# Reordering of the first sweep's side work: the pad wait on SP, the down-weight splitting on ACT, and the per-batch x normalisation step on DVE

A Trainium2 kernel in raw Bass, reviewed for correctness before it was run.

## The reference

~~~python
import numpy as np
import jax
import jax.numpy as jnp
def _softmax(x, axis=-1):
    return jax.nn.softmax(x, axis=axis)
def _gelu(x):
    return jax.nn.gelu(x, approximate=True)
def _silu(x):
    return jax.nn.silu(x)
def _sigmoid(x):
    return jax.nn.sigmoid(x)
def _layernorm(x, axis=-1, eps=1e-05):
    m = jnp.mean(x, axis=axis, keepdims=True)
    v = jnp.var(x, axis=axis, keepdims=True)
    return (x - m) / jnp.sqrt(v + eps)
def _scatter_add(tgt, idx, src, axis=0):
    return tgt.at[idx].add(src)
def _segment_sum(src, seg, n):
    return jax.ops.segment_sum(src, seg, n)
kernel_name = 'mk_xattn_ffn_d1_seqx_r4_d671fd'
def setup_inputs(seed: int=0):
    np.random.seed(seed)
    _w = jnp.asarray
    def _rec_inputs():
        import jax
        import jax.numpy as jnp
        _rk = jax.random.key(seed)
        x = -0.000125 + 0.9999 * jax.random.normal(jax.random.fold_in(_rk, 1), (64, 128, 512), jnp.float32)
        _lenS = 128 - jax.random.randint(jax.random.fold_in(_rk, 7), (64,), 0, max(1, 128 // 4) + 1, jnp.int32)
        _lenS2 = 128 - jax.random.randint(jax.random.fold_in(_rk, 8), (64,), 0, max(1, 128 // 4) + 1, jnp.int32)
        _ctx_2048P = jax.random.normal(jax.random.fold_in(_rk, 11), (64, 16, 512), jnp.float32)
        _ctx_2048c = jax.random.dirichlet(jax.random.fold_in(_rk, 511), 0.3 * jnp.ones((16,), jnp.float32), (64, 128))
        _ctx_2048t = jnp.einsum('bsk,bkd->bsd', _ctx_2048c, _ctx_2048P)
        _ctx_2048t = _ctx_2048t * jax.lax.rsqrt(jnp.mean(jnp.square(_ctx_2048t)) + 1e-12) * 0.953939
        ctx_2048 = -0.000514642 + 1.00011 * (_ctx_2048t + 0.3 * jax.random.normal(jax.random.fold_in(_rk, 611), (64, 128, 512), jnp.float32))
        _validS = jnp.arange(128)[None, :] < _lenS[:, None]
        _validS2 = jnp.arange(128)[None, :] < _lenS2[:, None]
        _causal = jnp.tril(jnp.ones((128, 128), dtype=bool))
        mask_BxS2_bk0 = jnp.logical_not(jnp.broadcast_to(_validS2[:, :], (64, 128)))
        return (x, ctx_2048, mask_BxS2_bk0)
    x, ctx_2048, mask_BxS2_bk0 = _rec_inputs()
    def _L0_xattn_setup():
        import jax, jax.numpy as jnp
        import numpy as np
        key = jax.random.key(seed)
        k1, k2, k3 = jax.random.split(key, 3)
        B, S, D, M = (8, 512, 512, 128)
        hidden_states = jax.random.normal(k1, (B, S, D), dtype=jnp.float32)
        memory_tokens = jax.random.normal(k2, (B, M, D), dtype=jnp.float32)
        memory_mask = jax.random.randint(k3, (B, M), 0, 2).astype(jnp.bool_)
        return {'hidden_states': hidden_states, 'memory_tokens': memory_tokens, 'memory_mask': memory_mask}
    _L0_xattn_all = _L0_xattn_setup()
    _L0_xattn_in = {k: v for k, v in _L0_xattn_all.items() if k in ()}
    del _L0_xattn_all
    def _L0_ffn_setup():
        import jax, jax.numpy as jnp
        import numpy as np
        B, S, H = (4, 512, 512)
        E = 8
        F = H // E
        TOPK = 2
        LORA_R = 16
        LORA_SCALE = 1.0
        key = jax.random.key(seed)
        ks = jax.random.split(key, 7)
        x = jax.random.normal(ks[0], (B, S, H), dtype=jnp.float32)
        G = jax.random.normal(ks[1], (H, E), dtype=jnp.float32)
        gate_w = jax.random.normal(ks[2], (E, F, H), dtype=jnp.float32) * np.float32(np.sqrt(2.0 / H))
        up_w = jax.random.normal(ks[3], (E, F, H), dtype=jnp.float32) * np.float32(np.sqrt(2.0 / H))
        down_w = jax.random.normal(ks[4], (E, H, F), dtype=jnp.float32) * np.float32(np.sqrt(2.0 / F))
        lora_A = jax.random.normal(ks[5], (E, LORA_R, H), dtype=jnp.float32) * np.float32(np.sqrt(2.0 / H))
        lora_B = jax.random.normal(ks[6], (E, H, LORA_R), dtype=jnp.float32) * np.float32(np.sqrt(2.0 / LORA_R))
        return {'x': x, 'G': G, 'gate_w': gate_w, 'up_w': up_w, 'down_w': down_w, 'lora_A': lora_A, 'lora_B': lora_B}
    _L0_ffn_all = _L0_ffn_setup()
    _L0_ffn_in = {k: v for k, v in _L0_ffn_all.items() if k in ('G', 'gate_w', 'up_w', 'down_w', 'lora_A', 'lora_B')}
    del _L0_ffn_all
    return {'x': x, 'ctx_2048': ctx_2048, 'mask_BxS2_bk0': mask_BxS2_bk0, 'L0_ffn_G': _L0_ffn_in['G'], 'L0_ffn_gate_w': _L0_ffn_in['gate_w'], 'L0_ffn_up_w': _L0_ffn_in['up_w'], 'L0_ffn_down_w': _L0_ffn_in['down_w'], 'L0_ffn_lora_A': _L0_ffn_in['lora_A'], 'L0_ffn_lora_B': _L0_ffn_in['lora_B']}
def reference(x, ctx_2048, mask_BxS2_bk0, L0_ffn_G, L0_ffn_gate_w, L0_ffn_up_w, L0_ffn_down_w, L0_ffn_lora_A, L0_ffn_lora_B):
    import jax
    import jax.numpy as jnp
    def _L0_xattn_ref(hidden_states, memory_tokens, memory_mask):
        import jax, jax.numpy as jnp
        import numpy as np
        B, S, D = hidden_states.shape
        scale = 1.0 / jnp.sqrt(jnp.asarray(D, hidden_states.dtype))
        scores = jnp.einsum('bsd,bmd->bsm', hidden_states, memory_tokens) * scale
        neg_inf = jnp.asarray(-1e+30, scores.dtype)
        scores = jnp.where(memory_mask[:, None, :], scores, neg_inf)
        attn = jax.nn.softmax(scores, axis=-1)
        readout = jnp.einsum('bsm,bmd->bsd', attn, memory_tokens)
        valid_b = jnp.any(memory_mask, axis=-1)
        out = jnp.where(valid_b[:, None, None], readout, jnp.zeros_like(readout))
        return out
    def _L0_ffn_ref(x, G, gate_w, up_w, down_w, lora_A, lora_B):
        import jax, jax.numpy as jnp
        import numpy as np
        B, S, H = (4, 512, 512)
        E = 8
        F = H // E
        TOPK = 2
        LORA_R = 16
        LORA_SCALE = 1.0
        scores = jax.nn.softmax(jnp.einsum('bsh,he->bse', x, G), axis=-1)
        value, indices = jax.lax.top_k(scores, TOPK)
        onehot = jax.nn.one_hot(indices, E, dtype=value.dtype)
        w = jnp.einsum('bsk,bske->bse', value, onehot)
        gate = jax.nn.silu(jnp.einsum('bsh,efh->bsef', x, gate_w))
        up = jnp.einsum('bsh,efh->bsef', x, up_w)
        gated = gate * up
        out = jnp.einsum('bsef,bse,ehf->bsh', gated, w, down_w)
        lr = jnp.einsum('bsh,erh->bser', x, lora_A)
        out = out + LORA_SCALE * jnp.einsum('bser,bse,ehr->bsh', lr, w, lora_B)
        return out
    x = x + _L0_xattn_ref(_layernorm(x, axis=-1), ctx_2048, mask_BxS2_bk0)
    x = x + _L0_ffn_ref(_layernorm(x, axis=-1), L0_ffn_G, L0_ffn_gate_w, L0_ffn_up_w, L0_ffn_down_w, L0_ffn_lora_A, L0_ffn_lora_B)
    return x
_drawn_inputs = setup_inputs
def setup_inputs(seed=0):
    import zlib
    import numpy as np
    out = dict(_drawn_inputs(seed))
    spreads = {}
    factors = {}
    for name, (base, spread) in spreads.items():
        noise = np.random.default_rng([zlib.crc32(name.encode()), seed]).standard_normal(out[name].shape)
        drawn = base * np.exp(spread * noise) if base else spread * noise
        out[name] = jnp.asarray(drawn.astype(out[name].dtype))
    for name, factor in factors.items():
        out[name] = (out[name] * factor).astype(out[name].dtype)
    return out
~~~

## The kernel before

This version passed the check below.

Parts that the change does not touch are left out, as marked.

~~~python
from contextlib import ExitStack
import numpy as np
import concourse.bass as bass
from concourse import mybir
F32 = mybir.dt.float32
F32R = mybir.dt.float32r
BF16 = mybir.dt.bfloat16
I32 = mybir.dt.int32
U32 = mybir.dt.uint32
U8 = mybir.dt.uint8
ALU = mybir.AluOpType
ACT = mybir.ActivationFunctionType
AX = mybir.AxisListType
B, S, D = 64, 128, 512
P = 128
KD = D // P
E, FE, R = 8, 64, 16
TOK = B * S
EPS = 1e-5
BIG = 1e30
SCALE = 1.0 / np.sqrt(float(D))
TB = 4
NB = B // TB
EP = E - 1
REGION = TOK + 2 * P
PADS = [REGION * e + P for e in range(EP)]
FIRST = [at + P for at in PADS]
NOWHERE = EP * REGION
ROWS = NOWHERE + P
XW, SHIFT, RSTD, W1, ROW1, W2, ROW2, TOKEN = 520, 512, 513, 514, 515, 516, 517, 518
ZW = D + XW
NQ = TOK // P + EP - 1
GU = 2 * FE + R
WE = KD * GU
Q = FE // 2
KG = 3 * Q
assert 2 * R == Q
BA = 11
KA = TB * BA - (EP - 1)
COVER = TB * BA + 2 * EP
KEPT = 64
GB, EB = 4, 3
assert E <= 1 << EB
GROUPS = [range(at, min(at + GB, hi)) for lo, hi in ((0, KA), (KA, NQ)) for at in range(lo, hi, GB)]
EARLY_GROUPS = -(-KA // GB)
assert COVER <= NQ
GP = 32
SEG = 3 * E
SWEEP = B + 2
WARM = 44, 12
SUMS_AT = sorted([*range(TB * 2 + 3, B, TB), B - 6, B - 2])
assert len(SUMS_AT) == 2 * E
TICKS = 2 * NQ + 3
TALLY, EARLY_TABLE = TB * BA + 4, TB * BA + 10
RANKED, SHARED, PACE, TABLE, SKIP = 1, 5, 3, 27, 34
RX, RC, RE = 11, 6, 16
assert RC % 2 == 0
CG, CT = D, D + E
CW = CT + KD * (S + E)
RO, RS = 9, 12
RI = RO + RS
IDENT, BEFORE, BASE, ROW0, LAST0, IOTA, NEXT, PART, SIGN, LOW, IDS, STRIPS, PACK = np.cumsum(
    [0, P, P, 2 * E, 2 * E, 2 * E, E, SEG, 1, 1, 1, TB, 2 * E]).tolist()
NCONST = PACK + len(GROUPS)
def xattn_moe(nc, x, cc, mask, wg, dn, g, consts, out):
    with ExitStack() as stack:
        def sb_of(held, name, shape, dt=F32):
            return held.enter_context(nc.sbuf_tensor(name, [P] + shape, dt))
        def sb(name, shape, dt=F32):
            return sb_of(stack, name, shape, dt)
        def sem(name):
            return stack.enter_context(nc.semaphore(name))
        def bank(name):
            return stack.enter_context(nc.psum_tensor(name, [P, 512], F32))
        bank0, bank1, bank2, bank3 = (bank(f"bank{i}") for i in range(4))
        rd_ps = [stack.enter_context(nc.psum_tensor(f"rd{i}", [P, 1024], F32)) for i in range(2)]
        RD, RG = 256, 768
        xT_ps, sc_ps, pT_ps, rt_ps = bank0, bank1, bank2, bank3
        GMEAN, TABLES, OVER, PROD, STRIP = 128, (64, 256), 448, 0, 128
# ... lines 80 to 98 left out
        Z = 16
# ... lines 100 to 133 left out
        x1_rows = nc.dram_tensor("x1_rows", (ROWS, XW), F32).ap()
        z_rows = nc.dram_tensor("z_rows", (ROWS, ZW), F32).ap()
# ... lines 136 to 139 left out
        mask_loaded = sem("mask_loaded")
        set_up, ones_set, pad_set, before_ready = sem("set_up"), sem("ones_set"), sem("pad_set"), sem("before_ready")
        st1_done, mv1_ready, early_step, norm_step, xn_ready = map(sem, ("st1_done", "mv1_ready", "early_step", "norm_step", "xn_ready"))
        x_stats, x1_stats, moment, x_scale_ready, x_norm_ready = map(sem, ("x_stats", "x1_stats", "moment", "x_scale_ready", "x_norm_ready"))
        xT_done, xnT_ready, scores_done = map(sem, ("xT_done", "xnT_ready", "scores_done"))
        any_ready, valid_done, valid_ready, bias_ready = map(sem, ("any_ready", "valid_done", "valid_ready", "bias_ready"))
        masked_ready, prob_ready, rinv_ready = map(sem, ("masked_ready", "prob_ready", "rinv_ready"))
        pT_done, pT_ready, readout_done, x1_ready = map(sem, ("pT_done", "pT_ready", "readout_done", "x1_ready"))
        avg_set, mean_done, mean_ready, g_centred = map(sem, ("avg_set", "mean_done", "mean_ready", "g_centred"))
        strips_done, strips_ready, prod_done, prod_ready, part_ready = map(
            sem, ("strips_done", "strips_ready", "prod_done", "prod_ready", "part_ready"))
        after_set = sem("after_set")
        top_ready, which_ready, pair_ready, gap_step, turn_step, lexp_ready, hot_ready = map(
            sem, ("top_ready", "which_ready", "pair_ready", "gap_step", "turn_step", "lexp_ready", "hot_ready"))
        lsum_ready, linv_ready, count_done, place_ready, row_ready, token_ready, weight_ready = map(
            sem, ("lsum_ready", "linv_ready", "count_done", "place_ready", "row_ready", "token_ready", "weight_ready"))
        x1_scattered = [sem(f"x1_scattered{i}") for i in range(RE // TB)]
        total_done, tab_set, tab_step, table_ready, tabT_done, tabT_ready = map(
            sem, ("total_done", "tab_set", "tab_step", "table_ready", "tabT_done", "tabT_ready"))
        lanes_done, skip_ready = sem("lanes_done"), sem("skip_ready")
        padded = [sem(f"padded{k}") for k in range(2)]
        row_loaded = [sem(f"row_loaded{i}") for i in range(RI)]
        row_left = [sem(f"row_left{i}") for i in range(RI)]
        h_ready, hT_done, hT_ready, gu_done, th_ready, t1_ready, gg_ready, ggT_done, hi_ready, lo_ready, again, y_done, z_ready = map(
            sem, ("h_ready", "hT_done", "hT_ready", "gu_done", "th_ready", "t1_ready", "gg_ready", "ggT_done", "hi_ready", "lo_ready",
                  "again", "y_done", "z_ready"))
        MOMENTS = 6
        def dn_part(i):
            return (dn_a, dn_b)[i % 2][:, i // 2, 0:D]
        def left(q, ring):
            return 16 * (q // ring)
        def all_left(n, slot, ring):
            return 16 * len(range(slot, n, ring))
        early = [(0, 1), (1, 2), (2, TB), (TB, TB + 2), (TB + 2, 2 * TB)]
        def early_group(n):
            return next(i for i, (lo, hi) in enumerate(early) if n < hi)
        def read_ahead(t):
            return {0: [], 1: [4, 5], 2: [6, 7], 3: [8, 9]}.get(t, [t + 6] if t + 6 < B else [])
        def in_sweep(t, stage):
            return 0 <= t - stage < B
        def blocks_of(i):
            return ((0, KA), (KA, NQ))[i]
        def groups_of(i):
            return ((0, EARLY_GROUPS), (EARLY_GROUPS, len(GROUPS)))[i]
        def in_tick(t, stage):
            return t - stage if 0 <= t - stage < 2 * NQ else None
        block = stack.enter_context(nc.Block())
        @block.sync
        def _(sp):
            def load_x(n):
                if n >= RX:
                    sp.wait_ge(x1_ready, n - RX + 1)
                sp.dma_start(x_sb[:, n % RX, 0:D], x[n]).then_inc(x_loaded[n % RX], 16)
            def load_cc(n):
                if n >= RC:
                    sp.wait_ge(readout_done, n - RC + 1)
                sp.dma_start(cc_sb[:, n % RC, :], cc[n]).then_inc(cc_loaded[n % RC], 16)
            load_x(0)
            load_x(1)
            load_x(2)
            load_cc(0)
            load_x(3)
            load_x(4)
            load_cc(1)
            load_x(5)
            load_cc(2)
            load_x(6)
            load_cc(3)
            load_x(7)
            load_x(8)
            load_cc(4)
            load_x(9)
            load_x(10)
            load_cc(5)
            sp.wait_ge(pad_set, 2)
            for n in range(5, B):
                if n + 1 < B:
                    load_cc(n + 1)
                if n + 6 < B:
                    load_x(n + 6)
                if n % 6 == 1 and (n - 7) // 6 in range(E):
                    e = (n - 7) // 6
                    sp.dma_start(wg_sb[:, e, :], wg[:, e, :]).then_inc(wg_loaded, 16)
                if n % 6 == 4 and (n - 10) // 6 in range(E):
                    at = (PADS + [NOWHERE])[(n - 10) // 6]
                    sp.dma_start(x1_rows[at:at + P, :], pad[:, D:ZW]).then_inc(padded[0], 16)
                if n + 6 in SUMS_AT:
                    i = SUMS_AT.index(n + 6)
                    sp.dma_start(dn_part(i).bitcast(F32), dn[:, i % 2, i // 2, :]).then_inc(dn_loaded, 16)
            def load_block(q):
                k, at = divmod(q, NQ)
                first = sp.value_load(first_row[KEPT:KEPT + 1, k, at:at + 1], min_val=0, max_val=ROWS - P)
                if q >= RI:
                    sp.wait_ge(row_left[q % RI], left(q, RI))
                if k == 0:
                    sp.dma_start(rows_of(q)[:, D:ZW], x1_rows[bass.ds(first, P), :]).then_inc(row_loaded[q % RI], 16)
                else:
                    sp.dma_start(rows_of(q), z_rows[bass.ds(first, P), :]).then_inc(row_loaded[q % RI], 16)
            def scattered(batches):
                for i in range(RE // TB):
                    sp.wait_ge(x1_scattered[i], all_left(batches, i, RE // TB) * TB)
            def blocks_left(n):
                for i in range(RI):
                    sp.wait_ge(row_left[i], all_left(n, i, RI))
            sp.wait_ge(tabT_ready, 1)
            sp.wait_ge(padded[0], 16 * E)
            scattered(BA)
            for q in range(2 * NQ):
                if q == RO:
                    for row in PADS + [NOWHERE]:
                        sp.dma_start(z_rows[row:row + P, :], pad[:]).then_inc(padded[1], 16)
                    sp.wait_ge(x1_ready, B)
                    sp.wait_ge(dn_ready, 2 * E)
                if q == KA:
                    sp.wait_ge(tabT_ready, 2)
                    scattered(NB)
                if q == NQ:
                    blocks_left(COVER)
                    sp.wait_ge(padded[1], 16 * E)
                if q == NQ + KA:
                    blocks_left(NQ)
                load_block(q)
            blocks_left(2 * NQ)
        @block.tensor
        def _(pe):
            def turn_x(n):
                pe.wait_ge(xn_ready, n + 1)
                if n >= 1:
                    pe.wait_ge(xnT_ready, n)
                for k in range(KD):
                    mm = pe.transpose(xT_ps[:, k * P:(k + 1) * P], xn[:, n % 2, k * P:(k + 1) * P], ident)
                mm.then_inc(xT_done, 1)
            def by_feature(n, k, width):
                at = CT + k * (S + E)
                return cc_sb[:, n % RC, at:at + width]
            def scores(n):
                pe.wait_ge(xnT_ready, n + 1)
                pe.wait_ge(cc_loaded[n % RC], 16 * (n // RC + 1))
                if n >= 1:
                    pe.wait_ge(masked_ready, n)
                    pe.wait_ge(part_ready, n)
                else:
                    pe.wait_ge(bias_ready, 2)
                    pe.wait_ge(before_ready, 1)
                pe.matmul(sc_ps[:, 0:S + E], tile_of[:, n:n + 1].broadcast_to([P, S]), bias[:], start=True, stop=False)
                for k in range(KD):
                    if k == KD // 2 and n >= 1:
                        turn_prob(n - 1)
                    mm = pe.matmul(sc_ps[:, 0:S + E], xnT[:, n % 2, k, :], by_feature(n, k, S + E), start=False, stop=(k == KD - 1))
                mm.then_inc(scores_done, 1)
            def strips_by_g(i):
                for n in (2 * i, 2 * i + 1):
                    pe.wait_ge(cc_loaded[n % RC], 16 * (n // RC + 1))
                if i == 0:
                    pe.wait_ge(g_centred, 2)
                else:
# ... lines 296 to 366 left out
            for t in range(SWEEP):
# ... lines 368 to 371 left out
                if t == B + 1:
                    turn_prob(B - 1)
                if in_sweep(t, 2) and t % 2 == 0:
                    context_by_g((t - 2) // 2)
                if in_sweep(t, 0):
                    turn_x(t)
                if in_sweep(t, 2):
                    readout(t - 2)
                if in_sweep(t, 1) and t % 2 == 1:
                    strips_by_g((t - 1) // 2)
                if in_sweep(t, 7) and (t - 7) % TB == 0:
                    rank((t - 7) // TB)
                if t == TALLY:
# ... lines 385 to 432 left out
            for t in range(TICKS):
# ... lines 434 to 450 left out
                if t == RANKED:
                    rank(NB - 1)
                if t == SHARED:
                    total(NB)
                if t == TABLE:
                    turn_table(1)
                if t == SKIP:
                    pe.wait_ge(tab_step, 49)
                    pe.wait_ge(tabT_ready, 2)
                    pe.matmul(rt_ps[:, OVER:OVER + 2 * (COVER - KA)], ones[:], lanes[:].rearrange("p k q -> p (k q)"), start=False, stop=True, skip_group_check=True).then_inc(lanes_done, 1)
        @block.scalar
        def _(act):
            def keep_xT(n):
                act.wait_ge(xT_done, n + 1)
                if n >= 2:
                    act.wait_ge(scores_done, n - 1)
                act.copy(xnT[:, n % 2, :, :], xT_ps[:].rearrange("p (k s) -> p k s", k=KD)).then_inc(xnT_ready, 1)
            def keep_pT(n):
                act.wait_ge(pT_done, n + 1)
                if n >= 2:
                    act.wait_ge(readout_done, n - 1)
                act.activation(pT[:, n % 2, :], pT_ps[:, 0:S], ACT.Copy, scale=valid[:, n:n + 1]).then_inc(pT_ready, 1)
            def keep_strips(i):
                act.wait_ge(strips_done, i + 1)
                if i >= 1:
                    act.wait_ge(prod_done, i)
                act.copy(g_parts[:], rd_ps[0][:, STRIP:STRIP + S]).then_inc(strips_ready, 1)
            def keep_prod(i):
                slot = 2 * i % RC
                act.wait_ge(prod_done, i + 1)
                act.copy(cc_sb[:, slot:slot + 2, CG:CT], rd_ps[0][:, PROD:PROD + 2 * E].rearrange("p (n e) -> p n e", n=2)).then_inc(prod_ready, 1)
            def normalise_x(n):
                m, b = divmod(n, TB)
                if m < 2:
                    act.wait_ge(early_step, 5 * early_group(n) + 5)
                else:
                    act.wait_ge(x_norm_ready, 2 * (m - 1))
                if n >= 2:
                    act.wait_ge(xT_done, n - 1)
                act.activation(xn[:, n % 2, :], x_sb[:, n % RX, 0:D], ACT.Identity, scale=norm[:, m % 2, 0, b, 1:2],
                               bias=norm[:, m % 2, 0, b, 0:1]).then_inc(xn_ready, 1)
            def down_hi(i):
                act.wait_ge(dn_loaded, 16 * (i + 1))
                if i >= 2:
                    act.wait_ge(dn_ready, i - 1)
                act.activation(dn_hi[:, i % 2, :].bitcast(F32R), dn_part(i).bitcast(F32), ACT.Copy, scale=const_sb[:, SIGN:SIGN + 1]).then_inc(dn_hi_ready, 1)
            def down_left(i):
                act.wait_ge(dn_hi_ready, i + 1)
                act.activation(dn_part(i).bitcast(F32), dn_part(i).bitcast(F32), ACT.Copy, scale=const_sb[:, LOW:LOW + 1]).then_inc(dn_low_left, 1)
            def softmax_exp(n):
                act.wait_ge(masked_ready, n + 1)
                if n >= 2:
                    act.wait_ge(pT_done, n - 1)
                    act.wait_ge(rinv_ready, n - 1)
                act.activation(prob[:, n % 2, :], masked[:, n % 2, :], ACT.Exp, scale=-1.0, bias=rowmin[:, n % 2, :],
                               accum_out=rowsum[:, n % 2, :]).then_inc(prob_ready, 1)
            def router_exp(m):
                act.wait_ge(gap_step, 2 * m + 2)
                act.wait_ge(turn_step, 2 * m + 2)
                act.activation(lexp[:], lexp[:], ACT.Exp).then_inc(lexp_ready, 1)
            act.dma_start(mask_sb[0:B, :], mask).then_inc(mask_loaded, 16)
            act.dma_start(const_sb[:], consts).then_inc(const_loaded, 16)
            act.dma_start(g_sb[:], g).then_inc(g_loaded, 16)
            act.wait_ge(const_loaded, 16)
            act.copy(tile_of[:], ident[:, 0:B]).then_inc(before_ready, 1)
            act.copy(before[:], const_sb[:, BEFORE:BEFORE + P]).then_inc(before_ready, 1)
            act.copy(base[:], const_sb[:, BASE:BASE + 2 * E]).then_inc(before_ready, 1)
            normalise_x(0)
            act.wait_ge(valid_done, 1)
            act.copy(valid[:], rt_ps[:, 0:B]).then_inc(valid_ready, 1)
            act.wait_ge(valid_ready, 1)
            for t in range(SWEEP):
                if in_sweep(t, 2) and t % 2 == 0:
                    keep_strips((t - 2) // 2)
                if in_sweep(t, 2):
                    keep_pT(t - 2)
                if in_sweep(t, 2) and t % 2 == 0:
                    keep_prod((t - 2) // 2)
                if in_sweep(t, 0):
                    keep_xT(t)
                if in_sweep(t, 1):
                    softmax_exp(t - 1)
                if in_sweep(t, -1):
                    normalise_x(t + 1)
                if in_sweep(t, 8) and (t - 8) % TB == 0:
                    router_exp((t - 8) // TB)
                if t + 2 in SUMS_AT:
                    down_hi(SUMS_AT.index(t + 2))
                if t + 1 in SUMS_AT:
                    down_left(SUMS_AT.index(t + 1))
            def normalise(q):
                row = rows_of(q)
                act.wait_ge(row_loaded[q % RI], 16 * (q // RI + 1))
                act.activation(row[:, 0:D], row[:, D:2 * D], ACT.Identity, scale=row[:, D + RSTD:D + RSTD + 1],
                               bias=row[:, D + SHIFT:D + SHIFT + 1]).then_inc(h_ready, 1)
            def keep_hT(q):
                act.wait_ge(hT_done, q + 1)
                if q >= 2:
                    act.wait_ge(gu_done, q - 1)
                act.copy(hT[:, q % 2, :, :], hT_ps[q % 2][:].rearrange("p (k s) -> p k s", k=KD)).then_inc(hT_ready, 1)
            def half_tanh(q):
                act.wait_ge(gu_done, q + 1)
                if q >= 2:
                    act.wait_ge(t1_ready, q - 1)
                act.activation(th[:, q % 2, :], gu_ps[q % 2][:, 0:FE], ACT.Tanh, scale=0.5).then_inc(th_ready, 1)
            def gated_hi(q):
                act.wait_ge(ggT_done, q + 1)
                if q >= 2:
                    act.wait_ge(y_done, q - 1)
                act.copy(ggT_a[0:KG, q % 2, :], gT_ps[0:KG, 0:P]).then_inc(hi_ready, 1)
            normalise(0)
            normalise(1)
            for t in range(TICKS):
                turn, into, gated, later = (in_tick(t, i) for i in (0, 1, 2, -2))
                if turn is not None:
                    keep_hT(turn)
                if into is not None:
                    half_tanh(into)
                if gated is not None:
                    gated_hi(gated)
                if later is not None and later < NQ:
                    normalise(later)
                if t == SHARED - 1:
                    router_exp(NB - 1)
        @block.vector
        def _(dve):
            def early_stats(n):
                dve.wait_ge(x_loaded[n % RX], 16 * (n // RX + 1))
                if n >= 2:
                    dve.wait_ge(mv1_ready, n - 1)
                dve.bn_stats(st1[:, n % 2, :], x_sb[:, n % RX, 0:D]).then_inc(st1_done, 1)
            def early_mean(n):
                dve.wait_ge(st1_done, n + 1)
                dve.bn_aggr(mv[:, n // TB, n % TB, :], st1[:, n % 2, :]).then_inc(mv1_ready, 1)
            def stats_x(n):
                m, b = divmod(n, TB)
                dve.wait_ge(x_loaded[n % RX], 16 * (n // RX + 1))
                if m >= 4 and b == 0:
                    dve.wait_ge(moment, MOMENTS * (m - 3))
                dve.bn_stats(stats[:, (m - 1) % 2, 0, b, :], x_sb[:, n % RX, 0:D]).then_inc(x_stats, 1)
            def kinds(j):
                return slice(0 if j + 1 < NB else 1, 2)
            def moment_sums(j):
                of = stats[:, j % 2, kinds(j), :, :]
                if j + 1 < NB:
                    dve.wait_ge(x_stats, TB * j)
                dve.wait_ge(x1_stats, TB * j)
                if j == 1:
                    dve.wait_ge(early_step, 5 * len(early))
                else:
                    dve.wait_ge(norm_step, 3 * (j - 1))
                    dve.wait_ge(x_norm_ready, 2 * min(j - 1, NB - 2))
                dve.tensor_tensor(apart[:, kinds(j), :], of[:, :, :, 1], of[:, :, :, 4], ALU.subtract).then_inc(moment, 1)
                dve.tensor_tensor(means[:, kinds(j), :], of[:, :, :, 1], of[:, :, :, 4], ALU.add).then_inc(moment, 1)
                dve.tensor_tensor(sums[:, kinds(j), :], of[:, :, :, 2], of[:, :, :, 5], ALU.add).then_inc(moment, 1)
            def moment_square(j):
                dve.wait_ge(moment, MOMENTS * (j - 1) + 1)
                dve.scalar_tensor_tensor(out=apart[:, kinds(j), :], in0=apart[:, kinds(j), :], scalar=D / 4.0, in1=apart[:, kinds(j), :],
                                         op0=ALU.mult, op1=ALU.mult).then_inc(moment, 1)
            def moment_add(j):
                dve.wait_ge(moment, MOMENTS * (j - 1) + 4)
                dve.tensor_tensor(sums[:, kinds(j), :], sums[:, kinds(j), :], apart[:, kinds(j), :], ALU.add).then_inc(moment, 1)
            def moment_var(j):
                dve.wait_ge(moment, MOMENTS * (j - 1) + 5)
                dve.tensor_scalar(var[:, kinds(j), :], sums[:, kinds(j), :], 1.0 / D, EPS, ALU.mult, ALU.add).then_inc(moment, 1)
            def x_norm(m):
                dve.wait_ge(x_scale_ready, m - 1)
                dve.wait_ge(moment, MOMENTS * (m - 1))
# ... lines 619 to 643 left out
            def add_readout(n):
                m, b = divmod(n, TB)
                dve.wait_ge(rinv_ready, n + 1)
                dve.wait_ge(readout_done, n + 1)
                if n >= RE and b == 0:
                    slots = RE // TB
                    dve.wait_ge(x1_scattered[m % slots], 16 * TB * (m // slots))
# ... lines 651 to 653 left out
            def stats_x1(n):
                m, b = divmod(n, TB)
                dve.wait_ge(x1_ready, n + 1)
                if m >= 2 and b == 0:
                    dve.wait_ge(moment, MOMENTS * (m - 1))
                dve.bn_stats(stats[:, (m + 1) % 2, 1, b, :], xe[:, n % RE, 0:D]).then_inc(x1_stats, 1)
# ... lines 660 to 662 left out
            def best(n):
                m, b = divmod(n, TB)
                dve.wait_ge(x1_ready, n + 1)
                if m >= 2 and b == 0:
                    dve.wait_ge(gap_step, 2 * (m - 1))
                dve.max(top[:, m % 2, b, :], xe[:, n % RE, D:D + E]).then_inc(top_ready, 1)
            def which_best(n):
                m, b = divmod(n, TB)
                dve.wait_ge(top_ready, n + 1)
                if m >= 2 and b == 0:
                    dve.wait_ge(pair_ready, m - 1)
                dve.max_index(which[:, m % 2, b, :], top[:, m % 2, b, :], xe[:, n % RE, D:D + E]).then_inc(which_ready, 1)
# ... lines 675 to 699 left out
            def locate_row(m):
                dve.wait_ge(place_ready, m + 1)
                with nc.allow_low_precision(reason="one row number and zeros, exact in float32"):
                    dve.tensor_reduce(xe[:, slots_of(m), ROW1:ROW2 + 1:2].bitcast(I32), place[:], AX.X, ALU.add).then_inc(row_ready, 1)
            def weigh_sum(m):
# ... lines 705 to 722 left out
            EARLY, LATE = 4, 26
# ... lines 724 to 811 left out
                dve.wait_ge(lanes_done, 1)
                dve.tensor_scalar(skip[:].rearrange("p k q -> p (k q)"), rt_ps[:, OVER:OVER + 2 * (COVER - KA)], q_here, float(ROWS),
                                  ALU.is_gt, ALU.mult).then_inc(skip_ready, 1)
            def keep_table(i):
                (lo, hi), (first, last) = blocks_of(i), groups_of(i)
                at = TABLES[i] + 2 * (last - first)
                dve.wait_ge(tabT_done, i + 1)
                dve.tensor_copy(packed[KEPT:KEPT + 1, :, first:last], rt_ps[KEPT:KEPT + 1, TABLES[i]:at].rearrange("p (k g) -> p k g", k=2))
                dve.tensor_copy(first_row[KEPT:KEPT + 1, :, lo:hi],
                                rt_ps[KEPT:KEPT + 1, at:at + 2 * (hi - lo)].rearrange("p (k q) -> p k q", k=2)).then_inc(tabT_ready, 1)
            dve.memset(zeros[:], 0.0)
            dve.memset(g_strip[:, :, E:GP], 0.0).then_inc(g_centred, 1)
            dve.memset(scan[0][:], 0.0).then_inc(tab_set, 1)
            dve.memset(scan[1][:], 0.0).then_inc(tab_set, 1)
            dve.memset(starts[:], float(NOWHERE)).then_inc(tab_set, 1)
            dve.memset(bounds[:], 0.0).then_inc(tab_set, 1)
            early_stats(0)
            early_mean(0)
            early_stats(1)
            early_mean(1)
            mask_rows()
            for n in (2, 3):
                early_stats(n)
                early_mean(n)
            for t in range(SWEEP):
                if in_sweep(t, 1):
                    mask_scores(t - 1)
                    keep_part(t - 1)
                j = t // TB if t % TB == 2 and t // TB in range(1, NB) else None
                if j is not None:
                    stats_x1(t - 3)
                if in_sweep(t, 3):
                    which_best(t - 3)
                if j is not None:
                    moment_sums(j)
                if in_sweep(t, 2):
                    row_weights(t - 2)
                if j is not None:
                    moment_square(j)
                if in_sweep(t, 6) and (t - 6) % TB == 0:
                    choose_pair((t - 6) // TB)
                if j is not None:
                    moment_add(j)
                if in_sweep(t, 8) and (t - 8) % TB == 0:
                    locate_place((t - 8) // TB)
                if in_sweep(t, 9) and (t - 9) % TB == 0:
                    weigh_inverse((t - 9) // TB)
                    number((t - 9) // TB)
                if in_sweep(t, 3) and j is None:
                    stats_x1(t - 3)
                if t == TALLY + 1:
                    early_counts()
                if t == TALLY + 2:
                    sum_step(EARLY, 0, E)
                if t == TALLY + 3:
                    place_blocks(EARLY + 3, E)
                if t == TALLY + 4:
                    jump_past(EARLY + 6, E)
                if t == TALLY + 5:
                    set_rows(EARLY + 11)
                if in_sweep(t, 6) and (t - 6) % TB == 0:
                    choose_hot((t - 6) // TB)
                if j is not None:
                    moment_var(j)
                if in_sweep(t, 8) and (t - 8) % TB == 0:
                    locate_row((t - 8) // TB)
                if in_sweep(t, 9) and (t - 9) % TB == 0:
                    weigh_row((t - 9) // TB)
                if t == 1:
                    centre_g()
                if t % TB == 3 and t // TB + 1 in range(2, NB):
                    x_norm(t // TB + 1)
                if t >= 3:
                    for n in read_ahead(t):
                        stats_x(n)
                else:
                    for n in read_ahead(t)[0:1]:
                        early_stats(n)
                if t == TALLY + 1:
                    early_filled()
                if t == TALLY + 2:
                    sum_step(EARLY, 1, E)
                if t == TALLY + 3:
                    place_starts(EARLY + 3, E)
                if t == TALLY + 4:
                    jump_sums(EARLY + 6, E)
                if in_sweep(t, 2):
                    add_readout(t - 2)
                if t == TALLY + 1:
                    early_scan()
                if t == TALLY + 2:
                    sum_step(EARLY, 2, E)
                if t == TALLY + 3:
                    jump_blocks(EARLY + 6, E)
                if t == TALLY + 4:
                    set_table(EARLY + 11)
                if t < 3:
                    for n in read_ahead(t)[0:1]:
                        early_mean(n)
                    for n in read_ahead(t)[1:]:
                        early_stats(n)
                        early_mean(n)
                if t == 1:
                    dve.wait_ge(tab_set, 4)
                    dve.wait_ge(const_loaded, 16)
                    dve.tensor_copy(starts[:, :, 0:E], per_pass(ROW0, E)).then_inc(tab_set, 1)
                if in_sweep(t, 2):
                    best(t - 2)
                if in_sweep(t, 8) and (t - 8) % TB == 0:
                    weigh_sum((t - 8) // TB)
                if t == EARLY_TABLE:
                    keep_table(0)
            which_best(B - 1)
            stats_x1(B - 1)
            choose_pair(NB - 1)
            moment_sums(NB)
            choose_hot(NB - 1)
            moment_square(NB)
            moment_add(NB)
            moment_var(NB)
            def twice(rows):
                return bass.AP(tensor=rows.tensor, offset=rows.offset, ap=[list(rows.ap[0]), [Q, 2], [1, Q + R]])
            def halves(rows):
                return rows.rearrange("p (i c) -> p i c", c=Q)
            def gated(q):
                j = q % 2
                dve.wait_ge(th_ready, q + 1)
                if q >= 2:
                    dve.wait_ge(gg_ready, q - 1)
                dve.scalar_tensor_tensor(out=halves(t1[:, j, :])[:, 0:3:2, :], in0=halves(th[:, j, :]), scalar=1.0, in1=halves(gu_ps[j][:, 0:FE]),
                                         op0=ALU.add, op1=ALU.mult).then_inc(t1_ready, 1)
                dve.wait_ge(t1_ready, q + 1)
                if q >= 2:
                    dve.wait_ge(ggT_done, q - 1)
                dve.tensor_tensor(gg[:, j, :].rearrange("p (i c) -> p i c", i=2), t1[:, j, :].rearrange("p (i c) -> p i c", i=2),
                                  twice(gu_ps[j][:, FE:GU]), ALU.mult).then_inc(gg_ready, 1)
            def gated_lo(q):
                dve.wait_ge(hi_ready, q + 1)
                if q >= 2:
                    dve.wait_ge(y_done, q - 1)
                dve.tensor_tensor(ggT_b[0:KG, q % 2, :], gT_ps[0:KG, 0:P], ggT_a[0:KG, q % 2, :].bitcast(F32), ALU.subtract).then_inc(lo_ready, 1)
            def gated_again(q):
# ... lines 954 to 966 left out
            for t in range(TICKS):
# ... lines 968 to 975 left out
                if t == RANKED + 1:
                    locate_place(NB - 1)
                    locate_row(NB - 1)
                if t == SHARED:
                    weigh_sum(NB - 1)
                    number(NB - 1)
                    weigh_inverse(NB - 1)
                    weigh_row(NB - 1)
                if t == SHARED + PACE:
                    late_counts()
# ... lines 986 to 1008 left out
        def _(pool):
# ... lines 1010 to 1075 left out
            pool.memset(avg, 1.0 / D).then_inc(avg_set, 1)
            pool.memset(pad[:], 0.0).then_inc(pad_set, 1)
            pool.wait_ge(set_up, 1)
            for i in range(len(early)):
                early_norms(i)
            pool.wait_ge(pad_set, 1)
            pool.wait_ge(const_loaded, 16)
            pool.tensor_scalar(after[:], const_sb[:, BEFORE:BEFORE + P], -1.0, 1.0, ALU.mult, ALU.add).then_inc(after_set, 1)
            pool.tensor_scalar(pad[:, D + ROW2:D + TOKEN + 1].bitcast(I32), const_sb[:, PART:PART + 1].broadcast_to([P, 2]), float(ROWS), None, ALU.add).then_inc(pad_set, 1)
            for t in range(SWEEP):
                if in_sweep(t, 10):
                    pool.wait_ge(x1_ready, min(t - 2, B))
                    scatter_x1(t - 10)
                if t % TB == 2 and t // TB + 1 in range(2, NB):
                    x_scale(t // TB + 1)
                if in_sweep(t, 6) and (t - 6) % TB == 0:
                    norms((t - 6) // TB)
                if in_sweep(t, 7) and (t - 7) % TB == 0:
                    gaps((t - 7) // TB)
                    turn_gaps((t - 7) // TB)
                if t in SUMS_AT:
                    down_parts(SUMS_AT.index(t))
            for n in range(SWEEP - 10, B - TB):
                scatter_x1(n)
            norms(NB - 1)
            gaps(NB - 1)
            turn_gaps(NB - 1)
            for q in range(2 * NQ):
                scatter_block(q)
                if q % 3 == 2 and q // 3 in range(TB):
                    scatter_x1(B - TB + q // 3)
def kernel(x, ctx_2048, mask_BxS2_bk0, L0_ffn_G, L0_ffn_gate_w, L0_ffn_up_w, L0_ffn_down_w, L0_ffn_lora_A, L0_ffn_lora_B):
# ... lines 1108 to 1128 left out
    consts[:, NEXT:NEXT + SEG] = np.tile(np.append(np.ones(E - 1), 1 - E), 3)
# ... lines 1130 to 1142 left out
    args = [nc.dram_tensor(n, a.shape, mybir.dt.from_np(a.dtype), kind="ExternalInput").ap() for n, a in arrays.items()]
    args.append(nc.dram_tensor("out_x", (TOK, D), F32, kind="ExternalOutput").ap())
# ... lines 1145 to 1147 left out
~~~

## The change

The change takes side work out of the critical path of the attention sweep. SP no longer waits for the pad tile before it enters its load loop; it waits only where the pad rows are first stored to DRAM. ACT prepares the halves of the down weights earlier in a tick, ahead of the transposed-x copy, with the in-place low part one tick later than before. The DVE tick is made shorter around the x statistics.

~~~diff
--- before.py
+++ after.py
@@ -210,9 +210,8 @@
             load_cc(4)
             load_x(9)
             load_x(10)
             load_cc(5)
-            sp.wait_ge(pad_set, 2)
             for n in range(5, B):
                 if n + 1 < B:
                     load_cc(n + 1)
                 if n + 6 < B:
@@ -221,8 +220,10 @@
                     e = (n - 7) // 6
                     sp.dma_start(wg_sb[:, e, :], wg[:, e, :]).then_inc(wg_loaded, 16)
                 if n % 6 == 4 and (n - 10) // 6 in range(E):
                     at = (PADS + [NOWHERE])[(n - 10) // 6]
+                    if n == 10:
+                        sp.wait_ge(pad_set, 2)
                     sp.dma_start(x1_rows[at:at + P, :], pad[:, D:ZW]).then_inc(padded[0], 16)
                 if n + 6 in SUMS_AT:
                     i = SUMS_AT.index(n + 6)
                     sp.dma_start(dn_part(i).bitcast(F32), dn[:, i % 2, i // 2, :]).then_inc(dn_loaded, 16)
@@ -525,20 +526,20 @@
                 if in_sweep(t, 2):
                     keep_pT(t - 2)
                 if in_sweep(t, 2) and t % 2 == 0:
                     keep_prod((t - 2) // 2)
+                if t + 2 in SUMS_AT:
+                    down_hi(SUMS_AT.index(t + 2))
+                if t in SUMS_AT:
+                    down_left(SUMS_AT.index(t))
                 if in_sweep(t, 0):
                     keep_xT(t)
                 if in_sweep(t, 1):
                     softmax_exp(t - 1)
                 if in_sweep(t, -1):
                     normalise_x(t + 1)
                 if in_sweep(t, 8) and (t - 8) % TB == 0:
                     router_exp((t - 8) // TB)
-                if t + 2 in SUMS_AT:
-                    down_hi(SUMS_AT.index(t + 2))
-                if t + 1 in SUMS_AT:
-                    down_left(SUMS_AT.index(t + 1))
             def normalise(q):
                 row = rows_of(q)
                 act.wait_ge(row_loaded[q % RI], 16 * (q // RI + 1))
                 act.activation(row[:, 0:D], row[:, D:2 * D], ACT.Identity, scale=row[:, D + RSTD:D + RSTD + 1],
@@ -878,10 +879,8 @@
                 if in_sweep(t, 9) and (t - 9) % TB == 0:
                     weigh_row((t - 9) // TB)
                 if t == 1:
                     centre_g()
-                if t % TB == 3 and t // TB + 1 in range(2, NB):
-                    x_norm(t // TB + 1)
                 if t >= 3:
                     for n in read_ahead(t):
                         stats_x(n)
                 else:
~~~

## The check

The check is the build for the chip, then a run in the instruction-level simulator with its race detector on. The run must end, and the outputs must be finite and agree with the reference within bounds. The ways it can end:

A. it passes
B. a data race: two accesses to the same memory (SBUF, PSUM or DRAM) that nothing orders, a PSUM bank conflict among them
C. a semaphore race: a wait that different increments can meet, or an increment or clear that is not ordered with a wait and can change what the wait sees
D. deadlock or hang: instructions wait on each other for ever, whether the build finds the cycle, the simulator stops, or the run times out
E. NaN or inf turns up in an output or on the way
F. wrong values: finite, but they differ from the reference by more than the check allows
G. a read of memory that was never written or still holds another tile's data, or an access out of bounds
H. the build refuses the kernel: no space, an operand or instruction that the hardware rules do not allow, or a check of the builder such as low-precision accumulation
I. the chip stops the program with an error

## The review, before the run

**SP, `pad_set`.** The store of `pad[:, D:ZW]` fires when `n % 6 == 4 and (n - 10) // 6 in range(E)`, so at n = 10, 16, ..., 52. The new wait sits under `if n == 10`, the first of these, and later stores follow it in SP's program order. The `z_rows` pad stores come later still. At n = 5 the first thing SP does is `load_cc(6)`, which waits for `readout_done` >= 1, so other loads still have their own guards. Safe.

**ACT, `down_hi` and `down_left`.** `SUMS_AT` is 11, 15, ..., 55, 58, 59, 62, 63, which is 16 entries.
- `down_hi(i)` runs two ticks before entry i, and `down_left(i)` now runs at the entry's own tick. Both lie inside `SWEEP` = 66, and the order hi(i) before left(i) holds, with `dn_hi_ready` between them.
- The tight pairs: hi(12) at 56, hi(13) at 57, left(12) at 58, left(13) at 59, hi(14) at 60, hi(15) at 61.
- hi(15) waits `dn_ready` >= 14, which needs parts 0 to 13. left(13) at tick 59 precedes it on ACT, so this adds no cycle.
- hi(13) at 57 needs parts up to 11, and left(11) is at 55. Safe.
- Pool's `down_parts` body is not shown. It is called at the same tick numbers, and a wait there on `dn_low_left` would be met by ACT before `keep_xT` of that tick.
- `dn_loaded` is shared by the loads as before, and SP issues each load at n = entry - 6, well ahead of use.

**DVE, `x_norm`.** This place deserves the least trust. The diff deletes `if t % TB == 3 and t // TB + 1 in range(2, NB): x_norm(t // TB + 1)` and adds no call anywhere. The hunk offsets agree: nothing is inserted between the ACT hunk and this one, and no hunk follows. The rest of the DVE sweep is printed and contains no other call.

The counts show what the call supplied. It ran for m = 2 to 15, which is 14 calls. ACT's `normalise_x` waits `act.wait_ge(x_norm_ready, 2 * (m - 1))`, which is 2 at m = 2 and 28 at m = 15. That is exactly two increments per call. The name and its wait on `x_scale_ready` fit: Pool's `x_scale` makes the scale, and `x_norm` turns it into the scale and bias pair in `norm`. A second caller hidden in the omitted lines would have made the counts wrong in the version that passed.

**Trace without the call.**
- The `early` groups cover n = 0 to 7 through `early_step`, so the first two batches normalise as before.
- At t = 7 ACT calls `normalise_x(8)`, where m = 2, and waits for `x_norm_ready` >= 2. The semaphore is 0 and nothing increments it. ACT stops there.
- PE's `turn_x(8)` waits `xn_ready` >= 9 and stops at t = 8.
- DVE at t = 9 needs `scores(8)` in `mask_scores(8)`, and no such scores exist. Had it got further, `moment_sums(2)` at t = 10 waits `x_norm_ready` >= 2 on DVE itself.
- SP and Pool stop behind `readout_done` and `x1_ready`, which no longer advance.

The cycle is not one of timing: the required increment does not exist in the program.

**Could something else come first?** A race on `norm`, `xn` or `var` would need an engine to pass a wait on `x_norm_ready`, and none can. `moment_sums(2)` cannot overwrite `sums` of the other batch for the same reason. The simulated part up to tick 7 is otherwise guarded as before, with only SP's order altered. No operand, shape, dtype or allocation changes, so a build refusal on those grounds is unlikely. No output can be compared, because the run does not end.

Chances: A 2%, B 2%, C 1%, D 92%, E 0.5%, F 1%, G 1%, H 0.5%, I 0%.

Forecast: D

## The result

The version deadlocked.

~~~text
DeadlockException: Deadlock detected!
simulate(): machine quiescent with 9 timeline(s) still parked — deadlock:
  core 0 I-12197: parked on SemWait { wait: SyncWait { sync_type: semaphore, id: 138, ant_name: Some("x_norm_ready"), wait_mode: sem_ge_imm, wait_value: Some(2), wait_reg: None }, receive_overhead_ns: 4 }
  core 0 I-14806: parked on SemWait { wait: SyncWait { sync_type: semaphore, id: 151, ant_name: Some("readout_done"), wait_mode: sem_ge_imm, wait_value: Some(7), wait_reg: None }, receive_overhead_ns: 11 }
  core 0 I-18544: parked on SemWait { wait: SyncWait { sync_type: semaphore, id: 152, ant_name: Some("x1_ready"), wait_mode: sem_ge_imm, wait_value: Some(8), wait_reg: None }, receive_overhead_ns: 8 }
  core 0 I-2781: parked on DeviceAcquire { device: Engine { engine: PE, component: WAIT_STAGE }, role: OTHER, parts: DeviceParts { mask: 65535, mode: 0 } }
  core 0 I-2781: parked on SemWait { wait: SyncWait { sync_type: semaphore, id: 158, ant_name: Some("strips_ready"), wait_mode: sem_ge_imm, wait_value: Some(4), wait_reg: None }, receive_overhead_ns: 29 }
  core 0 I-2783: parked on DeviceAcquire { device: Engine { engine: PE, component: WAIT_STAGE }, role: OTHER, parts: DeviceParts { mask: 65535, mode: 0 } }
  core 0 I-99: parked on SemWait { wait: SyncWait { sync_type: semaphore, id: 151, ant_name: Some("readout_done"), wait_mode: sem_ge_imm, wait_value: Some(7), wait_reg: None }, receive_overhead_ns: 0 }
  Core 0: ACT is stuck at I-12197 (EventSemaphore, just before kernel.py:491): x_norm_ready (Sem138) is 0 and must be >= 2. Nothing found on this core adds to it.
  Core 0: DVE is stuck at I-14806 (EventSemaphore, just before kernel.py:653): readout_done (Sem151) is 6 and must be >= 7. PE I-2792 (Matmult, kernel.py:323) would add 1, but comes 8 instructions after I-2781, where PE is stuck; 57 more instructions would add to it.
  Core 0: SP is stuck at I-99 (DMACopy, kernel.py:196): readout_done (Sem151) is 6 and must be >= 7. PE I-2792 (Matmult, kernel.py:323) would add 1, but comes 8 instructions after I-2781, where PE is stuck; 57 more instructions would add to it.
  Core 0: PE is stuck at I-2781 (Matmult, kernel.py:305): strips_ready (Sem158) is 3 and must be >= 4. ACT I-12201 (TensorCopy, kernel.py:478) would add 1, but comes 3 instructions after I-12197, where ACT is stuck; 28 more instructions would add to it.
[cut]
~~~

## The repair

A later version passed the same check. Against the failing version:

~~~diff
--- before.py
+++ after.py
@@ -910,18 +910,20 @@
                     for n in read_ahead(t)[1:]:
                         early_stats(n)
                         early_mean(n)
                 if t == 1:
                     dve.wait_ge(tab_set, 4)
                     dve.wait_ge(const_loaded, 16)
                     dve.tensor_copy(starts[:, :, 0:E], per_pass(ROW0, E)).then_inc(tab_set, 1)
                 if in_sweep(t, 2):
                     best(t - 2)
+                if t % TB == 2 and t // TB + 1 in range(2, NB):
+                    x_norm(t // TB + 1)
                 if in_sweep(t, 8) and (t - 8) % TB == 0:
                     weigh_sum((t - 8) // TB)
                 if t == EARLY_TABLE:
                     keep_table(0)
             which_best(B - 1)
             stats_x1(B - 1)
             choose_pair(NB - 1)
             moment_sums(NB)
             choose_hot(NB - 1)
~~~

## Why

**The fault.** The change deletes the only printed call of `x_norm`, and adds none:

`if t % TB == 3 and t // TB + 1 in range(2, NB):`
`x_norm(t // TB + 1)`

That call ran for m = 2 to 15, 14 times. ACT's `normalise_x` waits `act.wait_ge(x_norm_ready, 2 * (m - 1))`, which asks for 2 at m = 2 and 28 at m = 15. This fits two increments per call. With the call gone, `x_norm_ready` stays at 0. The tool says of ACT's wait "x_norm_ready (Sem138) is 0 and must be >= 2. Nothing found on this core adds to it."

**How the machine stops**, counted from code order:

- **ACT, tick 7.** `keep_pT(5)`, `keep_xT(7)` and `softmax_exp(6)` come first and run. Then `normalise_x(8)` has m = 2 and waits for 2. It is the first image outside the `early` groups, which cover n = 0 to 7. ACT parks here, so `keep_strips(3)`, the first ACT call of tick 8, is never reached.
- **PE, tick 8.** `strips_ready` is 3, from `keep_strips(0)` to `keep_strips(2)` at ticks 2, 4 and 6. PE needs 4. The printed call that fits is `context_by_g((t - 2) // 2)`, which is `context_by_g(3)`. It stands before `turn_x(8)` and `readout(6)`. PE waits for ACT.
- **DVE, tick 8.** `add_readout(6)` waits `dve.wait_ge(readout_done, n + 1)`, which is 7. The value is 6, from readouts 0 to 5. DVE waits for PE.
- **SP, n = 11.** `load_cc(12)` waits for 12 - 6 + 1 = 7 on the same semaphore.
- **A wait for `x1_ready` >= 8** is parked too. It fits Pool's `pool.wait_ge(x1_ready, min(t - 2, B))` at tick 10.

The tool's remainders agree. After the fourth `keep_strips`, 32 - 4 = 28 remain, and after the seventh readout 64 - 7 = 57.

So this is no circle of equal waits. PE, DVE and SP wait behind ACT, and ACT waits for an increment that the program no longer contains. Had DVE reached tick 10, `moment_sums(2)` would have met the same missing increment there.

**The repair.** Two added lines do the work:

`if t % TB == 2 and t // TB + 1 in range(2, NB):`
`x_norm(t // TB + 1)`

They run at ticks 6, 10, ..., 58, again for m = 2 to 15, so all 14 calls are back, each one tick earlier than in the version before the change. The first comes at DVE tick 6, ahead of ACT's wait at tick 7.

The place also suits what `x_norm` waits for. It waits `dve.wait_ge(moment, MOMENTS * (m - 1))`. In the same tick j = t // TB = m - 1, and `moment_var(j)`, the last of the six moment steps, stands earlier. Its other printed wait, on `x_scale_ready`, fits Pool's `x_scale`, whose body is not shown and which is called under the same condition on t. This is a cure: the missing increments are produced again and no wait is weakened.

The repair leaves SP's moved `pad_set` wait and ACT's moved `down_hi` and `down_left` as they were, and the version passed. Those edits have nothing to do with the failure.

**Not settled.** The body of `x_norm` past its two printed waits and that of `context_by_g` are left out above, so two increments per call, and that PE's wait at line 305 belongs to `context_by_g`, are inferred from counts and order. The engine that owns the `x1_ready` wait is not named in the part of the message shown.

## On a chip

Yes: the wait on `x_norm_ready` has no increment left in the program, so ACT would hang on a chip in the same place and the run would end in a timeout. This rests on the code and on the Trainium skill's "Debugging Trainium Hangs", which lists unsatisfiable semaphore waits first among the causes of kernel hangs; no chip run is shown.

## The review in hindsight

The review was right. The deciding step was to treat the deleted `x_norm` call as possibly half of a move, look for the other half, and find that the diff "adds no call anywhere". The count of 14 calls against waits from 2 to 28 then gave ACT's stop at `normalise_x(8)` in tick 7, which agrees with the wait the tool reports.

Two details of the trace behind ACT were off. "PE's `turn_x(8)` waits `xn_ready` >= 9 and stops at t = 8" passes over `context_by_g(3)`, which is printed before `turn_x` in the same tick and needs `keep_strips(3)` from ACT. PE stops there, on `strips_ready` >= 4. "DVE at t = 9 needs `scores(8)`" is one tick late: `add_readout(6)` at tick 8 already needs `readout(6)`, which PE issues after the stuck call. Reading the printed calls of the PE tick in order would have pointed to both, though the wait inside `context_by_g` is not printed.

The argument that a hidden second caller "would have made the counts wrong in the version that passed" is also loose, since a `wait_ge` accepts extra increments. None of this altered the outcome.

## What to carry to other kernels

When a change takes away a call that carries a semaphore increment, list every wait on that semaphore and find who still raises it, trip by trip. Unless the waits go too or the remaining increments still reach them in time, a call removed in one place needs its counterpart in another; if the total of increments no longer reaches the largest wait, the kernel hangs. In the hang report, start with the wait to which nothing adds: the other waits shown here were queued behind that engine.
